# A change to a kernel

A Trainium2 kernel in raw Bass. Each change is traced through the code before it is run; then its result is given, and at the end why.

## The inputs

From the reference program:

~~~python
kernel_name = 'mk_recurrent_d1_jaxref_r2_12dc44'
~~~

The reference program's inputs, by name, type and shape:

~~~text
L0_attn_x: float32 [4, 1024, 1024]
L0_attn_qkv_w: float32 [3072, 1024]
L0_attn_qkv_norm_w: float32 [1024]
L0_attn_proj_w: float32 [1024, 1024]
L0_attn_proj_norm_w: float32 [1024]
L0_attn_norm_w: float32 [1024]
L0_attn_s: float32 [16]
L0_ffn_weight: float32 [1024, 1024]
L0_ffn_bias: float32 [1024]
~~~

## The kernel

This version passes the check below. Parts that the changes do not touch are left out, as marked.

~~~python
from contextlib import ExitStack
import concourse.bass as bass
from concourse import mybir
ALU = mybir.AluOpType
ACT = mybir.ActivationFunctionType
AX_X = mybir.AxisListType.X
F32 = mybir.dt.float32
F32R = mybir.dt.float32r
F16 = mybir.dt.float16
F8 = mybir.dt.float8e4
P = 128
BANK = 512
T = 128
CHUNKS = 2
BT = CHUNKS * T
LN_EPS = 1e-5
NORM_EPS = 1e-6
F32_EPS = 2.0 ** -23
QKV_CLIP = 1e-5
FFN_EPS = 1e-10
MAGIC = 1.5 * 2.0 ** 23
Y_SCALE = 2.0 ** 10
FFN, QKV, PROJ = 0, 1, 2
DMA = 16
def numbered(events):
    return {event: n + 1 for n, event in enumerate(events)}
def program(nc, x, qkv_w, qkv_norm_w, proj_w, proj_norm_w, norm_w, decay, ffn_w, ffn_b, out):
    batch, seq, C = x.shape
    H = decay.shape[0]
    D = C // H
    NCB = C // P
    HALF = C // BANK
    CPH = NCB // HALF
    NB = batch * seq // BT
    NCHUNK = seq // T
    assert 2 * D == P and T == P and C == HALF * BANK and seq % BT == 0 and HALF == CHUNKS == 2
    PR = NCB
    x_rows = x.rearrange("b n c -> (b n) c")
    out_rows = out.rearrange("b n c -> (b n) c")
    with ExitStack() as ctx:
        def sb(name, shape, dt=F32):
            return ctx.enter_context(nc.sbuf_tensor(name, shape, dt))
        def ps(name, shape):
            return ctx.enter_context(nc.psum_tensor(name, shape, F32))
        def sem(name):
            return ctx.enter_context(nc.semaphore(name))
# ... lines 47 to 55 left out
        gate = sb("gate", [P, CHUNKS, C])
        Q_OFF, K_OFF = 0, PR * BT
        V_OFF = K_OFF + PR * BT
        QL_OFF = V_OFF + CHUNKS * C
        ST_OFF = QL_OFF + 2 * C
        SM_OFF = ST_OFF + 2 * PR * P
        SQ_OFF = SM_OFF + H * T
        PJ_OFF = SQ_OFF + 2 * PR * T
        OH_OFF = PJ_OFF + NCB * C
        OL_OFF = OH_OFF + CHUNKS * C
        RAW = (OL_OFF + CHUNKS * C) // C
        with nc.sbuf_tensor("raw", [P, RAW, C], F32) as raw:
# ... lines 68 to 81 left out
        mask = sb("mask", [P, 2, PR, T])
        lam_q = sb("lam_q", [P, PR, T])
        bias = sb("bias", [P, C])
        ident = sb("ident", [P, P])
        lam_k = sb("lam_k", [P, H])
        lam_T = sb("lam_T", [P, PR])
        s_tok = sb("s_tok", [P, H])
        s_pair = sb("s_pair", [P, PR])
        cols = sb("cols", [P, 3, NCB])
        peak = sb("peak", [P, 4])
        mean_sq = sb("mean_sq", [P, P])
        neg_magic = sb("neg_magic", [P, 1])
        to_end = sb("to_end", [P, 1])
# ... lines 95 to 99 left out
        ln = sb("ln", [P, 4, 24])
        og = sb("og", [P, 2, 4])
        junk = xt[:, 1, 0, :]
        diff = sq_sum[:, 0, 0, :]
        t_row = sq_sum[:, 0, 1, :]
        NG = 3
        ring = ps("ring", [P, NG, BANK])
        score_ps = ps("score_ps", [P, 2, CPH, T])
        o_ps = ps("o_ps", [P, 2, CPH, T])
        kv_ps = ps("kv_ps", [P, PR, D])
        turn_banks = [both[:, k, :, :].rearrange("p r t -> p (r t)") for both in (score_ps, o_ps) for k in range(2)]
        s_cols = [sem(f"cols_loaded{i}") for i in range(3)]
        s_bias, s_stok = sem("bias_loaded"), sem("s_tok_loaded")
        s_spair = [sem(f"s_pair_loaded{e}") for e in range(2)]
        s_ident, s_iota, s_cut = sem("ident_made"), sem("iotas_made"), sem("mask_cut")
        s_state0 = sem("state_zeroed")
        s_ones, s_peak, s_peak_all = sem("constants_set"), sem("peak_taken"), sem("peak_of_all")
        s_cols_made, s_neg, s_tables = sem("cols_made"), sem("decay_negated"), sem("tables_made")
        s_w = [sem(f"w_loaded{i}") for i in range(RAW)]
        s_abs_dve, s_abs_act = sem("w_abs_dve"), sem("w_abs_act")
# ... lines 120 to 136 left out
        def chunk(i, c):
            return i * CHUNKS + c
        def is_first(g):
            return g % NCHUNK == 0
        def is_last(g):
            return g % NCHUNK == NCHUNK - 1
        def passes_on(g):
            return g - g // NCHUNK
        def takes_over(g):
            return g - (g + NCHUNK - 1) // NCHUNK
        def of_half(i, c, h):
            return chunk(i, c) * HALF + h + 1
        QKV_TILES = 3 * NCB
# ... lines 150 to 155 left out
        ffn_loads = [("ffn", t) for t in range(NCB)]
        qkv_loads = [("qkv", t) for t in (*range(6, QKV_TILES), *range(6))]
        proj_loads = [("proj", t) for t in range(NCB)]
# ... lines 159 to 165 left out
        TURNED = len(turn_n)
        proj_units = [(a, b) for b in range(NCB // 2) for a in range(b + 1)]
        proj_banks = [bank for a, b in proj_units for bank in ([(a, b), (b, a)] if a != b else [(a, b)])]
        proj_n = {bank: TURNED + n + 1 for n, bank in enumerate(proj_banks)}
        TURNED_ALL = TURNED + len(proj_banks)
        sum_act = numbered(ffn_loads[1::2] + qkv_loads[1::2])
        sum_dve = numbered(ffn_loads[0::2] + qkv_loads[0::2] + proj_loads)
        sum_col = {key: n for n, key in enumerate(ffn_loads + proj_loads + qkv_loads)}
        N_MEAN = (NCB, QKV_TILES, NCB)
        FIRST = (0, 2 * NCB, NCB)
        CLIP = (0.0, QKV_CLIP, QKV_CLIP)
        means = [FFN, QKV, PROJ]
        tot_at = {which: n + 1 for n, which in enumerate(means)}
        SCALE_AT = {FFN: 0, QKV: 4, PROJ: 9}
        INV_FFN, FFN_SCALED, INV_QKV, ALPHA, INV_PROJ = 3, 4, 7, 9, 12
        ring_uses = [("y", 0, 0, 0), ("y", 0, 0, 1), ("mean", FFN), ("y", 0, 1, 0), ("y", 0, 1, 1)]
        ring_uses += [("ffn", 0, c, h) for c in range(CHUNKS) for h in range(HALF)] + [("mean", QKV)]
        ring_uses += [("qk", 0, j) for j in range(PR)]
        ring_uses += [("v", 0, 0, 0), ("mean", PROJ), ("v", 0, 0, 1), ("v", 0, 1, 0), ("v", 0, 1, 1)]
        for i in range(NB):
            if i > 0:
                for j in range(PR):
# ... lines 188 to 193 left out
            for c in range(CHUNKS):
# ... lines 195 to 199 left out
                    ring_uses.append(("ffn", i, c, 1))
                if c == 0:
                    for h in range(HALF):
                        ring_uses += [("y", i + 1, 0, h)] * (i + 1 < NB) + [("v", i, 1, h)] * (i > 0)
                else:
                    ring_uses.append(("total", i, 0))
                    ring_uses += [("y", i + 1, 1, h) for h in range(HALF) if i + 1 < NB]
# ... lines 207 to 209 left out
        def bank_of(*use):
            return ring_n[use] % NG
# ... lines 212 to 228 left out
        def emptied_before(*use):
            n = ring_n[use]
            return emptied(ring_uses[n - NG]) if n >= NG else None
        def over_tokens(col, n):
            return col.unsqueeze(2).to_broadcast([P, col.shape[1], n])
        def tensor_program(pe):
            def free_bank(*use):
                if (by := emptied_before(*use)) is not None:
                    pe.wait_ge(*by)
                return bank_of(*use)
            def mean(which):
                b = free_bank("mean", which)
                if which == FFN:
                    pe.wait_ge(s_ones, 6)
                pe.wait_ge(s_tot, tot_at[which])
                pe.matmul(ring[:, b, 0:1], mean_sq[:, :], wtot[:, which:which + 1],
                          start=True, stop=True).then_inc(s_tot_ps, 1)
            def turn_weights(kind, t):
                pe.wait_ge(s_round, round_n[kind, t])
                for half in range(HALF):
                    n = turn_n[kind, t, half]
                    if n > 4:
                        pe.wait_ge(s_wout, n - 4)
                    for j in range(CPH):
                        cb = half * CPH + j
                        ins = pe.transpose(turn_banks[n % 4][:, j * P:(j + 1) * P],
                                           raw[:, slot_of[kind, t], cb * P:(cb + 1) * P], ident[:, :])
                    ins.then_inc(s_turned, 1)
            def turn_proj(a, b):
                n = proj_n[a, b]
                pe.wait_ge(s_round, round_n["proj", 2 * a + 1])
                pe.wait_ge(s_wout, n - 4)
                for cb in range(2):
                    for t in range(2):
                        ins = pe.transpose(turn_banks[n % 4][:, (2 * cb + t) * P:(2 * cb + t + 1) * P],
                                           raw[:, slot_of["proj", 2 * a + t], (2 * b + cb) * P:(2 * b + cb + 1) * P],
                                           ident[:, :])
                ins.then_inc(s_turned, 1)
            def turn_y(i, c, half):
                pe.wait_ge(s_y, chunk(i, c) + 1)
                if (i, c, half) == (0, 0, 0):
                    pe.wait_ge(s_ident, 2)
                b = free_bank("y", i, c, half)
                for j in range(CPH):
                    cb = half * CPH + j
                    ins = pe.transpose(ring[:, b, j * P:(j + 1) * P], y[:, cb * P:(cb + 1) * P], ident[:, :])
                ins.then_inc(s_yt, 1)
            def ffn(i, c, half):
                ts = slice(c * T, (c + 1) * T)
                cs = slice(half * BANK, (half + 1) * BANK)
# ... lines 279 to 287 left out
            def project_qk(i, j):
                if i == 0:
                    pe.wait_ge(s_wout, turn_n["qkv", 2 * j + 1, 1])
                if j == 0:
                    pe.wait_ge(s_blo, of_half(i, 1, 1))
                b = free_bank("qk", i, j)
                for e in range(2):
                    o = (2 * j + e) * P
                    for cb in range(NCB):
                        for part in (b_hi, b_lo):
                            ins = pe.matmul(ring[:, b, e * BT:(e + 1) * BT], qkv_q[:, cb, o:o + P], part[:, cb, :],
                                            start=(cb == 0 and part is b_hi), stop=(cb == NCB - 1 and part is b_lo))
                ins.then_inc(s_qk, 1)
            def project_v(i, c, half):
                ts = slice(c * T, (c + 1) * T)
                cs = slice(half * BANK, (half + 1) * BANK)
                if i == 0 and c == 0:
                    pe.wait_ge(s_wout, turn_n["qkv", 2 * NCB + (half + 1) * CPH - 1, 1])
                b = free_bank("v", i, c, half)
                for cb in range(NCB):
                    for part in (b_hi, b_lo):
                        ins = pe.matmul(ring[:, b, :], part[:, cb, ts],
                                        qkv_q[:, cb, 2 * C + half * BANK:2 * C + (half + 1) * BANK],
                                        start=(cb == 0 and part is b_hi), stop=(cb == NCB - 1 and part is b_lo))
                ins.then_inc(s_vps, 1)
# ... lines 313 to 329 left out
            def turn_k(i, c):
                for half in range(HALF):
                    b = free_bank("k", i, c, half)
                    for j in range(CPH):
                        ins = pe.transpose(ring[:, b, j * P:(j + 1) * P], k_t[:, half * CPH + j, c * T:(c + 1) * T],
                                           ident[:, :])
                    ins.then_inc(s_kt, 1)
# ... lines 337 to 374 left out
            def output_scale(i, c):
                pe.wait_ge(s_red, chunk(i, c) + 1)
                b = free_bank("total", i, c)
                for kind in range(2):
                    ins = pe.matmul(ring[:, b, kind:kind + 1], sq_sum[:, c, kind, :], mean_w[:, :],
                                    start=True, stop=True)
                ins.then_inc(s_sqt, 1)
            def project_out(i, c, half):
                cs = slice(half * BANK, (half + 1) * BANK)
                pe.wait_ge(s_olo, PR * (chunk(i, c) + 1))
                b = free_bank("proj", i, c, half)
                for cb in range(NCB):
                    for part in (o_hi, o_lo):
                        ins = pe.matmul(ring[:, b, :], part[:, c, cb, :], proj_q[:, cb, cs],
                                        start=(cb == 0 and part is o_hi), stop=(cb == NCB - 1 and part is o_lo))
                ins.then_inc(s_pr, 1)
            def attention(i, c):
# ... lines 392 to 410 left out
                if c == 0:
                    for half in range(HALF):
                        if more:
                            turn_y(i + 1, 0, half)
                        if i > 0:
                            project_v(i, 1, half)
                else:
                    project_out(i, 0, 0)
                    project_out(i, 0, 1)
            turn_y(0, 0, 0)
            turn_y(0, 0, 1)
            mean(FFN)
            turn_y(0, 1, 0)
# ... lines 424 to 432 left out
            for j in range(PR):
                for t in range(3 * (j + 1), min(3 * (j + 2), QKV_TILES)):
                    turn_weights("qkv", t)
                project_qk(0, j)
            project_v(0, 0, 0)
            mean(PROJ)
            project_v(0, 0, 1)
            for n, (a, b) in enumerate(proj_banks):
                if n in (4, 8):
                    project_v(0, 1, n // 4 - 1)
                turn_proj(a, b)
            for i in range(NB):
                if i > 0:
# ... lines 446 to 458 left out
        def vector_program(dve):
            def sum_rows(key):
                col = sum_col[key]
                dve.wait_ge(s_w[slot_of[key]], loaded_at[key])
                dve.tensor_reduce(wsum[:, col:col + 1], raw[:, slot_of[key], :], AX_X, ALU.add,
                                  apply_absolute_value=True).then_inc(s_abs_dve, 1)
            def mean(which):
                first, n, at = FIRST[which], N_MEAN[which], SCALE_AT[which]
                dve.wait_ge(s_abs_dve, sum_dve[{FFN: ffn_loads[-2], QKV: qkv_loads[-2], PROJ: proj_loads[-1]}[which]])
                if which != PROJ:
                    dve.wait_ge(s_abs_act, sum_act[{FFN: ffn_loads[-1], QKV: qkv_loads[-1]}[which]])
                dve.tensor_reduce(wtot[:, which:which + 1], wsum[:, first:first + n], AX_X,
                                  ALU.add).then_inc(s_tot, 1)
                scale, inv = wscale[:, 2 * which:2 * which + 1], wscale[:, 2 * which + 1:2 * which + 2]
                dve.wait_ge(s_tot_ps, tot_at[which])
                dve.tensor_scalar(scale, ring[:, bank_of("mean", which), 0:1], 1.0 / (n * P), CLIP[which],
                                  ALU.mult, ALU.max).then_inc(s_scale, 1)
                dve.wait_ge(s_scale, at + 1)
                dve.tensor_scalar(inv, scale, FFN_EPS if which == FFN else 0.0, None, ALU.add).then_inc(s_scale, 1)
                dve.wait_ge(s_scale, at + 2)
                dve.reciprocal(inv, inv).then_inc(s_scale, 1)
            def round_weights(key):
                which = {"ffn": FFN, "qkv": QKV, "proj": PROJ}[key[0]]
                slot = slot_of[key]
                if round_n[key] in (round_n["ffn", 0], round_n["qkv", 0], round_n["proj", 0]):
                    dve.wait_ge(s_scale, {FFN: INV_FFN, QKV: INV_QKV, PROJ: INV_PROJ}[which])
                dve.wait_ge(s_w[slot], loaded_at[key])
                if key in sum_act:
                    dve.wait_ge(s_abs_act, sum_act[key])
                dve.tensor_scalar(raw[:, slot, :], raw[:, slot, :], wscale[:, 2 * which + 1:2 * which + 2], MAGIC,
                                  ALU.mult, ALU.add).then_inc(s_round, 1)
            def channel_peak():
                dve.wait_ge(s_cols[0], DMA)
                dve.tensor_reduce(peak[:, 0:1], cols[:, 0, :], AX_X, ALU.max,
                                  apply_absolute_value=True).then_inc(s_peak, 1)
            def channel_weights():
                dve.wait_ge(s_peak_all, 1)
                dve.tensor_scalar(peak[:, 2:3], peak[:, 1:2], 1e-30, None, ALU.max).then_inc(s_peak, 1)
                dve.wait_ge(s_peak, 2)
                dve.reciprocal(peak[:, 3:4], peak[:, 2:3]).then_inc(s_peak, 1)
                dve.wait_ge(s_peak, 3)
                dve.tensor_scalar(cols[:, 0, :], cols[:, 0, :], peak[:, 3:4], None, ALU.mult).then_inc(s_cols_made, 1)
            def output_weights():
                dve.wait_ge(s_cols[1], DMA)
                dve.wait_ge(s_cols[2], DMA)
                dve.scalar_tensor_tensor(out=cols[:, 2, :], in0=cols[:, 2, :], scalar=float(D) ** -0.5,
                                         in1=cols[:, 1, :], op0=ALU.mult, op1=ALU.mult).then_inc(s_cols_made, 1)
                dve.wait_ge(s_cols_made, 2)
                dve.tensor_tensor(cols[:, 1, :], cols[:, 1, :], cols[:, 1, :], ALU.mult).then_inc(s_cols_made, 1)
            def negate_decay():
                dve.wait_ge(s_iota, 3)
                dve.tensor_scalar(diff, diff, 0.0, None, ALU.max).then_inc(s_neg, 1)
                dve.wait_ge(s_stok, DMA)
                dve.tensor_scalar(s_tok[:, :], s_tok[:, :], -1.0, None, ALU.mult).then_inc(s_neg, 1)
                dve.wait_ge(s_spair[0], DMA)
                dve.wait_ge(s_spair[1], DMA)
                dve.tensor_scalar(s_pair[:, :], s_pair[:, :], -1.0, None, ALU.mult).then_inc(s_neg, 1)
            def norm_stats(i, c):
                g = chunk(i, c)
                k = ln[:, (i % 2) * CHUNKS + c, :]
                src = xt[:, i % 2, c, :]
                dve.wait_ge(s_x[i % 2][c], DMA * (i // 2 + 1))
                for half in range(HALF):
                    ins = dve.bn_stats(k[:, 6 * half:6 * half + 6], src[:, half * BANK:(half + 1) * BANK])
                ins.then_inc(s_stats, 1)
                dve.wait_ge(s_stats, 2 * g + 1)
                dve.bn_aggr(k[:, 12:14], k[:, 0:12]).then_inc(s_stats, 1)
                var, a, b = k[:, 13:14], k[:, 14:15], k[:, 15:17]
                dve.wait_ge(s_stats, 2 * g + 2)
                dve.tensor_scalar(a, var, LN_EPS, None, ALU.add).then_inc(s_lnvar, 1)
                dve.wait_ge(s_lnvar, 2 * g + 1)
                dve.scalar_tensor_tensor(out=b, in0=a.to_broadcast([P, 2]), scalar=F32_EPS,
                                         in1=var.to_broadcast([P, 2]), op0=ALU.mult, op1=ALU.add).then_inc(s_lnvar, 1)
            def normalise(i, c):
                g = chunk(i, c)
                k = ln[:, (i % 2) * CHUNKS + c, :]
                dve.wait_ge(s_rho, g + 1)
                if g > 0:
                    dve.wait_ge(s_yt, HALF * g)
                dve.tensor_scalar(y[:, :], xt[:, i % 2, c, :], k[:, 12:13], k[:, 20:21],
                                  ALU.subtract, ALU.mult).then_inc(s_y, 1)
            def split_a(i, c, half):
                n = of_half(i, c, half)
                hs, ts = slice(half * CPH, (half + 1) * CPH), slice(c * T, (c + 1) * T)
                bank = ring[:, bank_of("y", i, c, half), :].rearrange("p (j t) -> p j t", j=CPH)
                dve.wait_ge(s_ahi, n)
                if n == 1:
                    dve.wait_ge(s_cols_made, 1)
                if n > 2:
                    dve.wait_ge(s_blo, n - 2)
                dve.tensor_tensor(b_full[:, half, :, :], bank, over_tokens(cols[:, 0, hs], T),
                                  ALU.mult).then_inc(s_bf, 1)
                dve.tensor_tensor(a_lo[:, hs, ts], bank, a_hi[:, hs, ts], ALU.subtract).then_inc(s_alo, 1)
            def split_b(i, c, half):
                hs, ts = slice(half * CPH, (half + 1) * CPH), slice(c * T, (c + 1) * T)
                dve.wait_ge(s_bhi, of_half(i, c, half))
                dve.tensor_tensor(b_lo[:, hs, ts], b_full[:, half, :, :], b_hi[:, hs, ts],
                                  ALU.subtract).then_inc(s_blo, 1)
            def ffn_bias(i, c, half):
                cs = slice(half * BANK, (half + 1) * BANK)
                dve.wait_ge(s_ffn, of_half(i, c, half))
                if half == 0:
                    dve.wait_ge(s_beta, chunk(i, c) + 1)
                    if i > 0:
                        dve.wait_ge(s_add, of_half(i - 1, c, 1))
                if (i, c, half) == (0, 0, 0):
                    dve.wait_ge(s_bias, DMA)
                dve.scalar_tensor_tensor(
                    out=gate[:, c, cs], in0=ring[:, bank_of("ffn", i, c, half), :],
                    scalar=ln[:, (i % 2) * CHUNKS + c, 22:23], in1=bias[:, cs],
                    op0=ALU.mult, op1=ALU.add).then_inc(s_z, 1)
# ... lines 570 to 611 left out
            def split_o(i, c, half):
                g = chunk(i, c)
                k = HALF * g + half
                dve.wait_ge(s_ohi, CPH * (k + 1))
                for j in range(CPH):
                    r = half * CPH + j
                    dve.scalar_tensor_tensor(
                        out=o_lo[:, c, r, :], in0=o_ps[:, k % 2, j, :], scalar=cols[:, 2, r:r + 1],
                        in1=o_hi[:, c, r, :].bitcast(F32), op0=ALU.mult, op1=ALU.subtract).then_inc(s_olo, 1)
# ... lines 621 to 639 left out
            def attention(i, c):
# ... lines 641 to 671 left out
                else:
                    gate_out(i, 0, 0)
                    gate_out(i, 0, 1)
            dve.memset(mean_w[:, :], 1.0 / C).then_inc(s_ones, 1)
            dve.memset(halves[:, 0:2], -0.5).then_inc(s_ones, 1)
            dve.memset(halves[:, 2:3], 0.5).then_inc(s_ones, 1)
            dve.memset(halves[:, 3:4], -0.5).then_inc(s_ones, 1)
            dve.memset(mean_sq[:, :], 1.0 / C).then_inc(s_ones, 1)
            dve.memset(neg_magic[:, :], -MAGIC).then_inc(s_ones, 1)
            channel_peak()
            norm_stats(0, 0)
            norm_stats(0, 1)
            normalise(0, 0)
            channel_weights()
            sum_rows(("ffn", 0))
            sum_rows(("ffn", 2))
            split_a(0, 0, 0)
            split_a(0, 0, 1)
            sum_rows(("ffn", 4))
            split_b(0, 0, 0)
            split_b(0, 0, 1)
            normalise(0, 1)
            sum_rows(("ffn", 6))
            mean(FFN)
            dve.wait_ge(s_scale, INV_FFN)
            dve.tensor_scalar(wscale[:, 6:7], wscale[:, 0:1], 1.0 / Y_SCALE, None, ALU.mult).then_inc(s_scale, 1)
            for key in ffn_loads:
                round_weights(key)
            split_a(0, 1, 0)
            split_a(0, 1, 1)
            split_b(0, 1, 0)
            split_b(0, 1, 1)
            negate_decay()
            output_weights()
            of_qkv = qkv_loads[0::2]
            for key in of_qkv[:5]:
                sum_rows(key)
            ffn_bias(0, 0, 0)
            sum_rows(of_qkv[5])
            ffn_bias(0, 0, 1)
            sum_rows(of_qkv[6])
            sum_rows(of_qkv[7])
            ffn_bias(0, 1, 0)
            sum_rows(of_qkv[8])
            ffn_bias(0, 1, 1)
            for key in of_qkv[9:]:
                sum_rows(key)
            mean(QKV)
            dve.wait_ge(s_scale, INV_QKV)
            dve.tensor_tensor(wscale[:, 8:9], wscale[:, 2:3], peak[:, 2:3], ALU.mult).then_inc(s_scale, 1)
            dve.wait_ge(s_scale, INV_QKV + 1)
            dve.tensor_scalar(wscale[:, 7:8], wscale[:, 8:9], 1.0 / Y_SCALE, None, ALU.mult).then_inc(s_scale, 1)
            for t in range(QKV_TILES):
                round_weights(("qkv", t))
# ... lines 726 to 743 left out
        def scalar_program(act):
            def sum_rows(key):
                col, n = sum_col[key], sum_act[key]
                act.wait_ge(s_w[slot_of[key]], loaded_at[key])
                if n > 1:
                    act.wait_ge(s_abs_act, n - 1)
                act.activation(junk, raw[:, slot_of[key], :], ACT.Abs,
                               accum_out=wsum[:, col:col + 1]).then_inc(s_abs_act, 1)
            def weights_out(kind, t):
                dest = {"ffn": ffn_q, "qkv": qkv_q}[kind]
                for half in range(HALF):
                    n = turn_n[kind, t, half]
                    if n == 1:
                        act.wait_ge(s_ones, 6)
                    act.wait_ge(s_turned, n)
                    act.activation(dest[:, half * CPH:(half + 1) * CPH, t * P:(t + 1) * P],
                                   turn_banks[n % 4].rearrange("p (j o) -> p j o", j=CPH),
                                   ACT.Sign, bias=neg_magic[:, 0:1], saturate=False).then_inc(s_wout, 1)
            def proj_out(a, b):
                act.wait_ge(s_turned, max(proj_n[a, b], proj_n[b, a]))
                act.activation(proj_q[:, 2 * b:2 * b + 2, 2 * a * P:(2 * a + 2) * P],
                               turn_banks[proj_n[a, b] % 4].rearrange("p (j o) -> p j o", j=2),
                               ACT.Sign, bias=neg_magic[:, 0:1]).then_inc(s_wout, 1)
            def decay_tables():
                act.wait_ge(s_neg, 3)
                act.wait_ge(s_iota, 3)
                act.activation(lam_T[:, :], s_pair[:, :], ACT.Exp, scale=float(T)).then_inc(s_tables, 1)
                act.activation(lam_k[:, :], s_tok[:, :], ACT.Exp, scale=to_end[:, 0:1]).then_inc(s_tables, 1)
                for r in range(PR):
                    for h in (2 * r, 2 * r + 1):
                        act.activation(mask[:, h % 2, r, :], diff, ACT.Exp, scale=s_tok[:, h:h + 1]).then_inc(s_tables, 1)
                    act.activation(lam_q[:, r, :], t_row, ACT.Exp, scale=s_pair[:, r:r + 1]).then_inc(s_tables, 1)
            def high_a(i, c, half):
                hs, ts = slice(half * CPH, (half + 1) * CPH), slice(c * T, (c + 1) * T)
                bank = ring[:, bank_of("y", i, c, half), :].rearrange("p (j t) -> p j t", j=CPH)
                act.wait_ge(s_yt, of_half(i, c, half))
                if i > 0:
                    act.wait_ge(s_ffn, of_half(i - 1, c, 1))
                act.activation(a_hi[:, hs, ts], bank, ACT.Copy).then_inc(s_ahi, 1)
            def high_b(i, c, half):
                hs, ts = slice(half * CPH, (half + 1) * CPH), slice(c * T, (c + 1) * T)
                act.wait_ge(s_bf, of_half(i, c, half))
                if i > 0:
                    act.wait_ge(s_vps, of_half(i - 1, c, 1))
                act.activation(b_hi[:, hs, ts], b_full[:, half, :, :], ACT.Copy).then_inc(s_bhi, 1)
            def silu(i, c, half):
                n = of_half(i, c, half)
                cs = slice(half * BANK, (half + 1) * BANK)
                act.wait_ge(s_z, n)
                act.activation(gate[:, c, cs], gate[:, c, cs], ACT.Silu).then_inc(s_gate, 1)
            def qk_out(i, j):
                b = bank_of("qk", i, j)
                act.wait_ge(s_qk, PR * i + j + 1)
                if i == 0 and j == 0:
                    act.wait_ge(s_scale, ALPHA)
                bank = ring[:, b, :].rearrange("p (r t) -> p r t", r=2)
                if j in (0, CPH) and i > 0:
                    act.wait_ge(s_sc, HALF * chunk(i, 0))
                if j < CPH:
                    r = 2 * j
                    if i == 0:
                        act.wait_ge(s_turned, turn_n["qkv", (Q_OFF + r * BT) // C, 1])
                    elif j == 0:
                        act.wait_ge(s_ql, HALF * takes_over(chunk(i, 0)))
                    act.activation(q_t[:, r:r + 2, :], bank, ACT.Copy, scale=wscale[:, 7:8]).then_inc(s_q, 1)
                else:
                    r = 2 * j - PR
                    if i == 0:
                        act.wait_ge(s_turned, turn_n["qkv", (K_OFF + r * BT) // C, 1])
                    elif j == CPH:
                        act.wait_ge(s_kt, HALF * passes_on(chunk(i, 0)))
                    act.activation(k_t[:, r:r + 2, :], bank, ACT.Copy, scale=wscale[:, 7:8]).then_inc(s_k, 1)
            def v_out(i, c, half):
                act.wait_ge(s_vps, of_half(i, c, half))
                if i == 0:
                    act.wait_ge(s_turned, turn_n["qkv", V_OFF // C + c, 1])
                if i > 0 and half == 0:
                    act.wait_ge(s_o, HALF * (chunk(i - 1, c) + 1))
                act.activation(v_tok[:, c, half * BANK:(half + 1) * BANK], ring[:, bank_of("v", i, c, half), :],
                               ACT.Copy, scale=wscale[:, 7:8]).then_inc(s_v, 1)
            def take_o(i, c, half):
                g = chunk(i, c)
# ... lines 826 to 840 left out
            def attention(i, c):
# ... lines 842 to 852 left out
                if c == 0:
                    for half in range(HALF):
                        if more:
                            high_a(i + 1, 0, half)
                            high_b(i + 1, 0, half)
                        if i > 0:
                            v_out(i, 1, half)
            for n, w in enumerate((qkv_norm_w, norm_w, proj_norm_w)):
                act.dma_start(cols[:, n, :], w.rearrange("(a p) -> p a", p=P),
                              allow_slow_non_contiguous=True).then_inc(s_cols[n], DMA)
            act.dma_start(s_tok[:, :], decay.partition_broadcast(P)).then_inc(s_stok, DMA)
            by_side = decay.rearrange("(r e) -> e r", e=2)
            for e in range(2):
                act.dma_start(s_pair[e * D:(e + 1) * D, :], by_side[e].partition_broadcast(D),
                              allow_slow_non_contiguous=True).then_inc(s_spair[e], DMA)
            act.dma_start(bias[:, :], ffn_b.partition_broadcast(P)).then_inc(s_bias, DMA)
            sum_rows(("ffn", 1))
            high_a(0, 0, 0)
            high_a(0, 0, 1)
            sum_rows(("ffn", 3))
            high_b(0, 0, 0)
            high_b(0, 0, 1)
            sum_rows(("ffn", 5))
            sum_rows(("ffn", 7))
            high_a(0, 1, 0)
            high_a(0, 1, 1)
            of_qkv = qkv_loads[1::2]
            for t in range(NCB):
                weights_out("ffn", t)
                if t in (1, 3):
                    high_b(0, 1, t // 2)
                if t >= 4:
                    sum_rows(of_qkv[t - 4])
            decay_tables()
            for n, key in enumerate(of_qkv[4:]):
                sum_rows(key)
                if n in (1, 3, 5, 7):
                    silu(0, n // 4, n // 2 % 2)
            for t in range(3):
                weights_out("qkv", t)
            for j in range(PR):
                for t in range(3 * (j + 1), min(3 * (j + 2), QKV_TILES)):
                    weights_out("qkv", t)
                qk_out(0, j)
            v_out(0, 0, 0)
            v_out(0, 0, 1)
            for n, (a, b) in enumerate(proj_banks):
                if n in (5, 9):
                    v_out(0, 1, n // 4 - 1)
                proj_out(a, b)
            for i in range(NB):
                if i > 0:
                    for j in range(PR):
                        qk_out(i, j)
# ... lines 907 to 910 left out
        def gpsimd_program(pool):
            def norm_scale(i, c):
                g = chunk(i, c)
                k = ln[:, (i % 2) * CHUNKS + c, :]
                if g == 0:
                    pool.wait_ge(s_ones, 4)
                pool.wait_ge(s_lnvar, 2 * g + 2)
                pool.tensor_tensor(k[:, 17:20], k[:, 14:17], halves[:, 0:3], ALU.pow).then_inc(s_rms, 1)
                pool.wait_ge(s_rms, g + 1)
                pool.tensor_scalar(k[:, 20:21], k[:, 18:19], Y_SCALE, None, ALU.mult).then_inc(s_rho, 1)
                pool.tensor_tensor(k[:, 21:22], k[:, 17:18], k[:, 19:20], ALU.mult).then_inc(s_amp, 1)
                if i > 0:
                    ffn_scale(i, c)
            def ffn_scale(i, c):
                g = chunk(i, c)
                k = ln[:, (i % 2) * CHUNKS + c, :]
                if g == 0:
                    pool.wait_ge(s_scale, FFN_SCALED)
                pool.wait_ge(s_amp, g + 1)
                pool.tensor_tensor(k[:, 22:23], k[:, 21:22], wscale[:, 6:7], ALU.mult).then_inc(s_beta, 1)
# ... lines 931 to 979 left out
            def add_out(i, c, half):
                cs = slice(half * BANK, (half + 1) * BANK)
                o = xt[:, i % 2, c, cs]
                pool.wait_ge(s_m, of_half(i, c, half))
                pool.tensor_tensor(o, o, gate[:, c, cs], ALU.add).then_inc(s_add, 1)
# ... lines 985 to 1002 left out
            pool.affine_select(out=ident[:, :], in_=ident[:, :], compare_op=ALU.not_equal, fill=1.0, base=0,
                               pattern=[[-1, P]], channel_multiplier=1).then_inc(s_ident, 1)
            pool.iota(diff, pattern=[[1, T]], base=0, channel_multiplier=-1,
                      allow_small_or_imprecise_dtypes=True).then_inc(s_iota, 1)
            pool.iota(t_row, pattern=[[1, T]], base=0, channel_multiplier=0,
                      allow_small_or_imprecise_dtypes=True).then_inc(s_iota, 1)
            pool.iota(to_end[:, :], pattern=[[1, 1]], base=T, channel_multiplier=-1,
                      allow_small_or_imprecise_dtypes=True).then_inc(s_iota, 1)
            pool.wait_ge(s_peak, 1)
            pool.partition_all_reduce(peak[:, 1:2], peak[:, 0:1], P, bass.bass_isa.ReduceOp.max).then_inc(s_peak_all, 1)
            norm_scale(0, 0)
            norm_scale(0, 1)
            ffn_scale(0, 0)
            ffn_scale(0, 1)
            pool.wait_ge(s_tables, 2 + 3 * PR)
            pool.affine_select(out=mask[:, :, :, :], in_=mask[:, :, :, :], compare_op=ALU.is_ge, fill=0.0, base=0,
                               pattern=[[0, 2], [0, PR], [1, T]], channel_multiplier=-1).then_inc(s_cut, 1)
# ... lines 1020 to 1036 left out
            def load_weights(kind, t):
                slot, last = slot_of[kind, t], last_in_slot[kind, t]
                if last is not None:
                    sync.wait_ge(s_turned, turn_n[last[0], last[1], 1])
                w = {"ffn": ffn_w, "qkv": qkv_w, "proj": proj_w}[kind]
                sync.dma_start(raw[:, slot, :], w[t * P:(t + 1) * P, :]).then_inc(s_w[slot], DMA)
            def load_x(i, c):
                row = (i * CHUNKS + c) * T
                if i >= 2:
                    sync.wait_ge(s_out[i % 2][c], DMA * (i // 2))
                sync.dma_start(xt[:, i % 2, c, :], x_rows[row:row + T, :]).then_inc(s_x[i % 2][c], DMA)
            def store(i, c):
                row = (i * CHUNKS + c) * T
                sync.wait_ge(s_add, of_half(i, c, 1))
                sync.dma_start(out_rows[row:row + T, :], xt[:, i % 2, c, :]).then_inc(s_out[i % 2][c], DMA)
                if i + 2 < NB:
                    load_x(i + 2, c)
# ... lines 1054 to 1075 left out
_INS = ["L0_attn_x", "L0_attn_qkv_w", "L0_attn_qkv_norm_w", "L0_attn_proj_w", "L0_attn_proj_norm_w",
        "L0_attn_norm_w", "L0_attn_s", "L0_ffn_weight", "L0_ffn_bias"]
def kernel(**inputs):
# ... lines 1079 to 1083 left out
    for name in _INS:
        a = np.ascontiguousarray(inputs[name])
        arrays[f"in_{name}"] = a
        args.append(nc.dram_tensor(f"in_{name}", a.shape, mybir.dt.from_np(a.dtype), kind="ExternalInput").ap())
    shape = arrays["in_L0_attn_x"].shape
    args.append(nc.dram_tensor("out_0", shape, F32, kind="ExternalOutput").ap())
# ... lines 1090 to 1093 left out
~~~

## The check

Each version is built for the chip and then run in the instruction-level simulator with its race detector on. The run must end, and the outputs must be finite and agree with the reference within bounds. A version can fail by a data race, a semaphore race, a deadlock, NaN or inf, wrong values, a read of memory that it has not written, or a refusal by the build. The simulator fills memory that was never written with NaN and refuses most reads of bytes that still belong to an earlier tile. The race detector takes semaphore waits and drains, with what follows from them, as order. Queue order serves between TensorE's matmuls and transposes, except in the row-tile case below; on another engine it does not order a compute instruction's write after an earlier compute instruction's read, whatever the distance. It also counts as data races, when nothing orders them, two engines on one PSUM bank and 32-partition quadrant, reads included; two matmuls from different row tiles of one tiling mode into one bank and quadrant; and two Pool instructions in which different Q7 cores both read or both write the same 16 partitions, the cores being counted from each operand's start partition. A wait on an engine's compute instruction covers its earlier compute instructions. Most reads of SBUF or PSUM bytes last written under another tensor's name are refused, padding included.

## Change 1, to the kernel above

~~~diff
--- before.py
+++ after.py
@@ -88,6 +88,7 @@
         s_tok = sb("s_tok", [P, H])
         s_pair = sb("s_pair", [P, PR])
         cols = sb("cols", [P, 3, NCB])
+        col_rows = sb("col_rows", [3 * NCB, P])
         peak = sb("peak", [P, 4])
         mean_sq = sb("mean_sq", [P, P])
         neg_magic = sb("neg_magic", [P, 1])
@@ -100,6 +101,7 @@
         ln = sb("ln", [P, 4, 24])
         og = sb("og", [P, 2, 4])
         junk = xt[:, 1, 0, :]
+        norm_row = gate[:, 1, :]
         diff = sq_sum[:, 0, 0, :]
         t_row = sq_sum[:, 0, 1, :]
         NG = 3
@@ -109,11 +111,11 @@
         kv_ps = ps("kv_ps", [P, PR, D])
         turn_banks = [both[:, k, :, :].rearrange("p r t -> p (r t)") for both in (score_ps, o_ps) for k in range(2)]
         s_cols = [sem(f"cols_loaded{i}") for i in range(3)]
-        s_bias, s_stok = sem("bias_loaded"), sem("s_tok_loaded")
-        s_spair = [sem(f"s_pair_loaded{e}") for e in range(2)]
+        s_bias, s_stok, s_row = sem("bias_loaded"), sem("s_tok_loaded"), sem("norm_row_loaded")
+        s_cols_ps, s_cols_in = sem("cols_turned"), sem("cols_taken")
         s_ident, s_iota, s_cut = sem("ident_made"), sem("iotas_made"), sem("mask_cut")
         s_state0 = sem("state_zeroed")
-        s_ones, s_peak, s_peak_all = sem("constants_set"), sem("peak_taken"), sem("peak_of_all")
+        s_ones, s_peak = sem("constants_set"), sem("peak_taken")
         s_cols_made, s_neg, s_tables = sem("cols_made"), sem("decay_negated"), sem("tables_made")
         s_w = [sem(f"w_loaded{i}") for i in range(RAW)]
         s_abs_dve, s_abs_act = sem("w_abs_dve"), sem("w_abs_act")
@@ -168,8 +170,10 @@
         proj_banks = [bank for a, b in proj_units for bank in ([(a, b), (b, a)] if a != b else [(a, b)])]
         proj_n = {bank: TURNED + n + 1 for n, bank in enumerate(proj_banks)}
         TURNED_ALL = TURNED + len(proj_banks)
-        sum_act = numbered(ffn_loads[1::2] + qkv_loads[1::2])
-        sum_dve = numbered(ffn_loads[0::2] + qkv_loads[0::2] + proj_loads)
+        qkv_act = [key for n, key in enumerate(qkv_loads) if n % 2 or n in (8, 16)]
+        qkv_dve = [key for key in qkv_loads if key not in qkv_act]
+        sum_act = numbered(ffn_loads[1::2] + qkv_act)
+        sum_dve = numbered(ffn_loads[0::2] + qkv_dve + proj_loads)
         sum_col = {key: n for n, key in enumerate(ffn_loads + proj_loads + qkv_loads)}
         N_MEAN = (NCB, QKV_TILES, NCB)
         FIRST = (0, 2 * NCB, NCB)
@@ -180,8 +184,8 @@
         INV_FFN, FFN_SCALED, INV_QKV, ALPHA, INV_PROJ = 3, 4, 7, 9, 12
         ring_uses = [("y", 0, 0, 0), ("y", 0, 0, 1), ("mean", FFN), ("y", 0, 1, 0), ("y", 0, 1, 1)]
         ring_uses += [("ffn", 0, c, h) for c in range(CHUNKS) for h in range(HALF)] + [("mean", QKV)]
-        ring_uses += [("qk", 0, j) for j in range(PR)]
-        ring_uses += [("v", 0, 0, 0), ("mean", PROJ), ("v", 0, 0, 1), ("v", 0, 1, 0), ("v", 0, 1, 1)]
+        ring_uses += [("qk", 0, j) for j in range(PR - 1)] + [("mean", PROJ), ("qk", 0, PR - 1)]
+        ring_uses += [("v", 0, 0, 0), ("v", 0, 0, 1)]
         for i in range(NB):
             if i > 0:
                 for j in range(PR):
@@ -200,7 +204,7 @@
                     ring_uses.append(("ffn", i, c, 1))
                 if c == 0:
                     for h in range(HALF):
-                        ring_uses += [("y", i + 1, 0, h)] * (i + 1 < NB) + [("v", i, 1, h)] * (i > 0)
+                        ring_uses += [("y", i + 1, 0, h)] * (i + 1 < NB) + [("v", i, 1, h)]
                 else:
                     ring_uses.append(("total", i, 0))
                     ring_uses += [("y", i + 1, 1, h) for h in range(HALF) if i + 1 < NB]
@@ -243,6 +247,11 @@
                 pe.wait_ge(s_tot, tot_at[which])
                 pe.matmul(ring[:, b, 0:1], mean_sq[:, :], wtot[:, which:which + 1],
                           start=True, stop=True).then_inc(s_tot_ps, 1)
+            def turn_columns():
+                pe.wait_ge(s_ident, 2)
+                for n in range(3):
+                    pe.wait_ge(s_cols[n], DMA)
+                pe.transpose(kv_ps[:, 0, 0:3 * NCB], col_rows[:, :], ident[0:3 * NCB, 0:3 * NCB]).then_inc(s_cols_ps, 1)
             def turn_weights(kind, t):
                 pe.wait_ge(s_round, round_n[kind, t])
                 for half in range(HALF):
@@ -266,8 +275,6 @@
                 ins.then_inc(s_turned, 1)
             def turn_y(i, c, half):
                 pe.wait_ge(s_y, chunk(i, c) + 1)
-                if (i, c, half) == (0, 0, 0):
-                    pe.wait_ge(s_ident, 2)
                 b = free_bank("y", i, c, half)
                 for j in range(CPH):
                     cb = half * CPH + j
@@ -412,11 +419,11 @@
                     for half in range(HALF):
                         if more:
                             turn_y(i + 1, 0, half)
-                        if i > 0:
-                            project_v(i, 1, half)
+                        project_v(i, 1, half)
                 else:
                     project_out(i, 0, 0)
                     project_out(i, 0, 1)
+            turn_columns()
             turn_y(0, 0, 0)
             turn_y(0, 0, 1)
             mean(FFN)
@@ -433,13 +440,12 @@
             for j in range(PR):
                 for t in range(3 * (j + 1), min(3 * (j + 2), QKV_TILES)):
                     turn_weights("qkv", t)
+                if j == PR - 1:
+                    mean(PROJ)
                 project_qk(0, j)
-            project_v(0, 0, 0)
-            mean(PROJ)
-            project_v(0, 0, 1)
             for n, (a, b) in enumerate(proj_banks):
-                if n in (4, 8):
-                    project_v(0, 1, n // 4 - 1)
+                if n in (4, 10):
+                    project_v(0, 0, n // 10)
                 turn_proj(a, b)
             for i in range(NB):
                 if i > 0:
@@ -464,9 +470,9 @@
                                   apply_absolute_value=True).then_inc(s_abs_dve, 1)
             def mean(which):
                 first, n, at = FIRST[which], N_MEAN[which], SCALE_AT[which]
-                dve.wait_ge(s_abs_dve, sum_dve[{FFN: ffn_loads[-2], QKV: qkv_loads[-2], PROJ: proj_loads[-1]}[which]])
+                dve.wait_ge(s_abs_dve, sum_dve[{FFN: ffn_loads[-2], QKV: qkv_dve[-1], PROJ: proj_loads[-1]}[which]])
                 if which != PROJ:
-                    dve.wait_ge(s_abs_act, sum_act[{FFN: ffn_loads[-1], QKV: qkv_loads[-1]}[which]])
+                    dve.wait_ge(s_abs_act, sum_act[{FFN: ffn_loads[-1], QKV: qkv_act[-1]}[which]])
                 dve.tensor_reduce(wtot[:, which:which + 1], wsum[:, first:first + n], AX_X,
                                   ALU.add).then_inc(s_tot, 1)
                 scale, inv = wscale[:, 2 * which:2 * which + 1], wscale[:, 2 * which + 1:2 * which + 2]
@@ -487,20 +493,19 @@
                     dve.wait_ge(s_abs_act, sum_act[key])
                 dve.tensor_scalar(raw[:, slot, :], raw[:, slot, :], wscale[:, 2 * which + 1:2 * which + 2], MAGIC,
                                   ALU.mult, ALU.add).then_inc(s_round, 1)
-            def channel_peak():
-                dve.wait_ge(s_cols[0], DMA)
-                dve.tensor_reduce(peak[:, 0:1], cols[:, 0, :], AX_X, ALU.max,
-                                  apply_absolute_value=True).then_inc(s_peak, 1)
             def channel_weights():
-                dve.wait_ge(s_peak_all, 1)
+                dve.wait_ge(s_cols_ps, 1)
+                dve.tensor_copy(cols[:, :, :].rearrange("p n a -> p (n a)"), kv_ps[:, 0, 0:3 * NCB]).then_inc(s_cols_in, 1)
+                dve.wait_ge(s_row, DMA)
+                dve.tensor_reduce(peak[:, 1:2], norm_row, AX_X, ALU.max, apply_absolute_value=True).then_inc(s_peak, 1)
+                dve.wait_ge(s_peak, 1)
                 dve.tensor_scalar(peak[:, 2:3], peak[:, 1:2], 1e-30, None, ALU.max).then_inc(s_peak, 1)
                 dve.wait_ge(s_peak, 2)
                 dve.reciprocal(peak[:, 3:4], peak[:, 2:3]).then_inc(s_peak, 1)
                 dve.wait_ge(s_peak, 3)
+                dve.wait_ge(s_cols_in, 1)
                 dve.tensor_scalar(cols[:, 0, :], cols[:, 0, :], peak[:, 3:4], None, ALU.mult).then_inc(s_cols_made, 1)
             def output_weights():
-                dve.wait_ge(s_cols[1], DMA)
-                dve.wait_ge(s_cols[2], DMA)
                 dve.scalar_tensor_tensor(out=cols[:, 2, :], in0=cols[:, 2, :], scalar=float(D) ** -0.5,
                                          in1=cols[:, 1, :], op0=ALU.mult, op1=ALU.mult).then_inc(s_cols_made, 1)
                 dve.wait_ge(s_cols_made, 2)
@@ -509,10 +514,11 @@
                 dve.wait_ge(s_iota, 3)
                 dve.tensor_scalar(diff, diff, 0.0, None, ALU.max).then_inc(s_neg, 1)
                 dve.wait_ge(s_stok, DMA)
+                by_side = s_tok[:, :].rearrange("p (r e) -> p e r", e=2)
+                for e in range(2):
+                    rows = slice(e * D, (e + 1) * D)
+                    dve.tensor_scalar(s_pair[rows, :], by_side[rows, e, :], -1.0, None, ALU.mult).then_inc(s_neg, 1)
                 dve.tensor_scalar(s_tok[:, :], s_tok[:, :], -1.0, None, ALU.mult).then_inc(s_neg, 1)
-                dve.wait_ge(s_spair[0], DMA)
-                dve.wait_ge(s_spair[1], DMA)
-                dve.tensor_scalar(s_pair[:, :], s_pair[:, :], -1.0, None, ALU.mult).then_inc(s_neg, 1)
             def norm_stats(i, c):
                 g = chunk(i, c)
                 k = ln[:, (i % 2) * CHUNKS + c, :]
@@ -678,44 +684,36 @@
             dve.memset(halves[:, 3:4], -0.5).then_inc(s_ones, 1)
             dve.memset(mean_sq[:, :], 1.0 / C).then_inc(s_ones, 1)
             dve.memset(neg_magic[:, :], -MAGIC).then_inc(s_ones, 1)
-            channel_peak()
             norm_stats(0, 0)
             norm_stats(0, 1)
+            sum_rows(("ffn", 0))
             normalise(0, 0)
+            sum_rows(("ffn", 2))
             channel_weights()
-            sum_rows(("ffn", 0))
-            sum_rows(("ffn", 2))
             split_a(0, 0, 0)
             split_a(0, 0, 1)
+            normalise(0, 1)
             sum_rows(("ffn", 4))
-            split_b(0, 0, 0)
-            split_b(0, 0, 1)
-            normalise(0, 1)
             sum_rows(("ffn", 6))
             mean(FFN)
             dve.wait_ge(s_scale, INV_FFN)
             dve.tensor_scalar(wscale[:, 6:7], wscale[:, 0:1], 1.0 / Y_SCALE, None, ALU.mult).then_inc(s_scale, 1)
             for key in ffn_loads:
                 round_weights(key)
+            split_b(0, 0, 0)
+            split_b(0, 0, 1)
             split_a(0, 1, 0)
             split_a(0, 1, 1)
             split_b(0, 1, 0)
             split_b(0, 1, 1)
             negate_decay()
             output_weights()
-            of_qkv = qkv_loads[0::2]
-            for key in of_qkv[:5]:
+            beside = {qkv_dve[4]: (0, 0), qkv_dve[6]: (0, 1), qkv_dve[8]: (1, 0)}
+            for key in qkv_dve:
                 sum_rows(key)
-            ffn_bias(0, 0, 0)
-            sum_rows(of_qkv[5])
-            ffn_bias(0, 0, 1)
-            sum_rows(of_qkv[6])
-            sum_rows(of_qkv[7])
-            ffn_bias(0, 1, 0)
-            sum_rows(of_qkv[8])
+                if key in beside:
+                    ffn_bias(0, *beside[key])
             ffn_bias(0, 1, 1)
-            for key in of_qkv[9:]:
-                sum_rows(key)
             mean(QKV)
             dve.wait_ge(s_scale, INV_QKV)
             dve.tensor_tensor(wscale[:, 8:9], wscale[:, 2:3], peak[:, 2:3], ALU.mult).then_inc(s_scale, 1)
@@ -764,15 +762,15 @@
                 act.activation(proj_q[:, 2 * b:2 * b + 2, 2 * a * P:(2 * a + 2) * P],
                                turn_banks[proj_n[a, b] % 4].rearrange("p (j o) -> p j o", j=2),
                                ACT.Sign, bias=neg_magic[:, 0:1]).then_inc(s_wout, 1)
-            def decay_tables():
-                act.wait_ge(s_neg, 3)
-                act.wait_ge(s_iota, 3)
-                act.activation(lam_T[:, :], s_pair[:, :], ACT.Exp, scale=float(T)).then_inc(s_tables, 1)
-                act.activation(lam_k[:, :], s_tok[:, :], ACT.Exp, scale=to_end[:, 0:1]).then_inc(s_tables, 1)
-                for r in range(PR):
-                    for h in (2 * r, 2 * r + 1):
-                        act.activation(mask[:, h % 2, r, :], diff, ACT.Exp, scale=s_tok[:, h:h + 1]).then_inc(s_tables, 1)
-                    act.activation(lam_q[:, r, :], t_row, ACT.Exp, scale=s_pair[:, r:r + 1]).then_inc(s_tables, 1)
+            def decay_tables(r):
+                if r == 0:
+                    act.wait_ge(s_neg, 4)
+                    act.wait_ge(s_iota, 3)
+                    act.activation(lam_T[:, :], s_pair[:, :], ACT.Exp, scale=float(T)).then_inc(s_tables, 1)
+                    act.activation(lam_k[:, :], s_tok[:, :], ACT.Exp, scale=to_end[:, 0:1]).then_inc(s_tables, 1)
+                for h in (2 * r, 2 * r + 1):
+                    act.activation(mask[:, h % 2, r, :], diff, ACT.Exp, scale=s_tok[:, h:h + 1]).then_inc(s_tables, 1)
+                act.activation(lam_q[:, r, :], t_row, ACT.Exp, scale=s_pair[:, r:r + 1]).then_inc(s_tables, 1)
             def high_a(i, c, half):
                 hs, ts = slice(half * CPH, (half + 1) * CPH), slice(c * T, (c + 1) * T)
                 bank = ring[:, bank_of("y", i, c, half), :].rearrange("p (j t) -> p j t", j=CPH)
@@ -815,7 +813,7 @@
                     act.activation(k_t[:, r:r + 2, :], bank, ACT.Copy, scale=wscale[:, 7:8]).then_inc(s_k, 1)
             def v_out(i, c, half):
                 act.wait_ge(s_vps, of_half(i, c, half))
-                if i == 0:
+                if i == 0 and half == 0:
                     act.wait_ge(s_turned, turn_n["qkv", V_OFF // C + c, 1])
                 if i > 0 and half == 0:
                     act.wait_ge(s_o, HALF * (chunk(i - 1, c) + 1))
@@ -855,51 +853,45 @@
                         if more:
                             high_a(i + 1, 0, half)
                             high_b(i + 1, 0, half)
-                        if i > 0:
-                            v_out(i, 1, half)
+                        v_out(i, 1, half)
+            act.dma_start(s_tok[:, :], decay.partition_broadcast(P)).then_inc(s_stok, DMA)
             for n, w in enumerate((qkv_norm_w, norm_w, proj_norm_w)):
-                act.dma_start(cols[:, n, :], w.rearrange("(a p) -> p a", p=P),
-                              allow_slow_non_contiguous=True).then_inc(s_cols[n], DMA)
-            act.dma_start(s_tok[:, :], decay.partition_broadcast(P)).then_inc(s_stok, DMA)
-            by_side = decay.rearrange("(r e) -> e r", e=2)
-            for e in range(2):
-                act.dma_start(s_pair[e * D:(e + 1) * D, :], by_side[e].partition_broadcast(D),
-                              allow_slow_non_contiguous=True).then_inc(s_spair[e], DMA)
+                act.dma_start(col_rows[n * NCB:(n + 1) * NCB, :], w.rearrange("(a p) -> a p", p=P)).then_inc(s_cols[n], DMA)
+            act.dma_start(norm_row, qkv_norm_w.partition_broadcast(P)).then_inc(s_row, DMA)
             act.dma_start(bias[:, :], ffn_b.partition_broadcast(P)).then_inc(s_bias, DMA)
             sum_rows(("ffn", 1))
+            sum_rows(("ffn", 3))
             high_a(0, 0, 0)
             high_a(0, 0, 1)
-            sum_rows(("ffn", 3))
+            sum_rows(("ffn", 5))
+            sum_rows(("ffn", 7))
             high_b(0, 0, 0)
             high_b(0, 0, 1)
-            sum_rows(("ffn", 5))
-            sum_rows(("ffn", 7))
+            sum_rows(qkv_act[0])
             high_a(0, 1, 0)
             high_a(0, 1, 1)
-            of_qkv = qkv_loads[1::2]
             for t in range(NCB):
                 weights_out("ffn", t)
-                if t in (1, 3):
-                    high_b(0, 1, t // 2)
-                if t >= 4:
-                    sum_rows(of_qkv[t - 4])
-            decay_tables()
-            for n, key in enumerate(of_qkv[4:]):
+                if t % 2:
+                    sum_rows(qkv_act[(t + 1) // 2])
+                if t in (4, 6):
+                    high_b(0, 1, t // 2 - 2)
+            for key in qkv_act[5:]:
                 sum_rows(key)
-                if n in (1, 3, 5, 7):
-                    silu(0, n // 4, n // 2 % 2)
             for t in range(3):
                 weights_out("qkv", t)
             for j in range(PR):
                 for t in range(3 * (j + 1), min(3 * (j + 2), QKV_TILES)):
                     weights_out("qkv", t)
+                decay_tables(j)
                 qk_out(0, j)
-            v_out(0, 0, 0)
-            v_out(0, 0, 1)
             for n, (a, b) in enumerate(proj_banks):
-                if n in (5, 9):
-                    v_out(0, 1, n // 4 - 1)
+                if n in (5, 11):
+                    v_out(0, 0, n // 11)
                 proj_out(a, b)
+            for c in range(CHUNKS):
+                for half in range(HALF):
+                    silu(0, c, half)
             for i in range(NB):
                 if i > 0:
                     for j in range(PR):
@@ -1008,8 +1000,6 @@
                       allow_small_or_imprecise_dtypes=True).then_inc(s_iota, 1)
             pool.iota(to_end[:, :], pattern=[[1, 1]], base=T, channel_multiplier=-1,
                       allow_small_or_imprecise_dtypes=True).then_inc(s_iota, 1)
-            pool.wait_ge(s_peak, 1)
-            pool.partition_all_reduce(peak[:, 1:2], peak[:, 0:1], P, bass.bass_isa.ReduceOp.max).then_inc(s_peak_all, 1)
             norm_scale(0, 0)
             norm_scale(0, 1)
             ffn_scale(0, 0)
~~~

### Trace

1. The hunks, in order.
- New SBUF tensor `col_rows` [24, 128]; `norm_row` aliases `gate[:, 1, :]`.
- `s_spair` and `s_peak_all` go; `s_row`, `s_cols_ps`, `s_cols_in` come.
- Row sums are redivided into `qkv_act` and `qkv_dve`.
- `ring_uses`: `("mean", PROJ)` precedes the last `qk`; `("v", 0, 1, h)` moves into the loop.
- `turn_columns` transposes `col_rows` into `kv_ps`; the `s_ident` wait moves there.
- TensorE: `project_v` and `mean(PROJ)` move.
- VectorE `mean` waits are renamed.
- `channel_weights` copies `cols` from PSUM and takes the peak from `norm_row`.
- `output_weights` loses two `s_cols` waits.
- `negate_decay` builds `s_pair` from `s_tok`.
- The VectorE prologue is reordered.
- `decay_tables` runs per `r`, waiting `s_neg` 4.
- `v_out` waits on `s_turned` only for half 0.
- ScalarE DMAs and prologue are reordered; `silu` moves to its end.
- The Pool all-reduce goes.

2. Sizes. `C == HALF * BANK` gives C = 1024, NCB = PR = 8, CPH = 4, D = 64, H = 16, QKV_TILES = 24.

3. `turn_columns`. Three DMAs fill rows 0-7, 8-15 and 16-23 of `col_rows`, with `col_rows[8n+a, p] = w[128a+p]`. TensorE waits on `s_ident` 2 and all three `s_cols` at 16. The input is [24, 128] and the identity [24, 24], both from partition 0; the output is [128, 24] fp32, within the 64 columns of `kv_ps[:, 0, :]`. The copy gives `cols[p, n, a] = w[128a+p]`, the old layout. `dve.wait_ge(s_cols_ps, 1)` orders the copy behind the transpose. Later TensorE writes to `kv_ps` are in lines left out. `turn_y` comes after `turn_columns` on the TensorE queue, so the moved `s_ident` wait still precedes it.

4. Readers of `cols`. Is the scale of `cols[:, 0, :]` ordered after the copy? `dve.wait_ge(s_cols_in, 1)` closes it. That wait stands on the VectorE queue before `output_weights`, so the reads of `cols[:, 1:3]` are covered too. `s_peak` counts 1, 2, 3 for reduce, max, reciprocal, matching the three waits.

5. `norm_row`. The DMA writes `gate[:, 1, :]` under the name `gate`, and `dve.wait_ge(s_row, DMA)` precedes the reduce. Every partition holds the whole vector, so the maximum equals the old all-reduce. Can `ffn_bias(0, 1, 0)` overwrite those bytes before the reduce has read them? `dve.wait_ge(s_peak, 1)` waits on the reduce itself and stands earlier on the same queue; the write is ordered.

6. `negate_decay`, by hand. After `dve.wait_ge(s_stok, DMA)`:
- e = 0: reads `by_side[0:64, 0, :]`, the even columns of `s_tok` on partitions 0-63, writes `s_pair[0:64]`; `s_neg` becomes 2.
- e = 1: reads the odd columns of `s_tok` on partitions 64-127, writes `s_pair[64:128]`; `s_neg` becomes 3.
- next: `dve.tensor_scalar(s_tok[:, :], s_tok[:, :], -1.0, ...)` writes all 16 columns on all 128 partitions; `s_neg` becomes 4.

The operands are legal: starts at partitions 0 and 64, one SBUF input each. In program order the values are right: `s_pair[p, r] = -decay[2r+e]`. `act.wait_ge(s_neg, 4)` matches four increments and covers all of them for ScalarE.

7. Is the in-place write of `s_tok` ordered after the two reads of step 6? The three instructions are adjacent on VectorE. No `wait_ge` lies between the loop and the write; the only waits in the function, `s_iota` 3 and `s_stok` 16, come before the reads. The check states that on an engine other than TensorE queue order does not order a compute instruction's write after an earlier compute instruction's read, whatever the distance. The Trainium skill, VectorE: DVE Perf Modes, says that an instruction that is not held may start before the earlier ones have finished, and that the pipeline DRAIN is no data fence. The old code never read `s_tok` into another tensor on VectorE, because `s_pair` came by its own DMAs. The read by each loop instruction and the write by the last one overlap in bytes and have no semaphore between them: a write-after-read race, present on every schedule that reaches this function.

8. Is `negate_decay` reached, or does something block first? The prologue, by engine:
- VectorE `sum_rows(("ffn", 0))` needs only its load. `normalise(0, 0)` needs `s_rho` 1 from Pool, whose `norm_scale` no longer sits behind `s_peak`. `channel_weights` needs TensorE's first instruction.
- `split_a(0, 0, h)` needs `s_ahi` 1, 2: ScalarE sums ffn 1, 3, then `high_a`, which needs `s_yt` 1, 2 from `turn_y(0, 0, h)`. Met.
- `normalise(0, 1)` needs `s_yt` 2 and `s_rho` 2. Met.
- `mean(FFN)` needs `s_abs_act` 4 (ffn 7), which ScalarE issues with only load waits; TensorE's `mean(FFN)` takes ring use 2.
- `split_b(0, 0, h)` needs `s_bhi` 1, 2; `high_b` needs `s_bf` 1, 2, already given.
- `split_a(0, 1, h)` needs `s_ahi` 3, 4 and `s_blo` 1, 2. ScalarE first does `sum_rows(qkv_act[0])`, tile 7, then `high_a(0, 1, h)`.
- `split_b(0, 1, 0)` needs `high_b(0, 1, 0)` at t = 4, and `split_b(0, 1, 1)` needs t = 6. Before these ScalarE does `weights_out("ffn", 0..6)`, which rest on rounding already issued, and sums of `qkv_act[1..3]`, which are loads 3, 5, 7.

The slot map, the sync program and the TensorE order after `turn_y(0, 1, 0)` are left out. The printed waits form no cycle up to `negate_decay`.

9. Sum split. `qkv_act` takes n = 1, 3, ..., 23 plus 8 and 16: 14 keys; `qkv_dve` has 10. ScalarE sums index 0, then 1-4 at t = 1, 3, 5, 7, then 5-13, in the order `sum_act` numbers them (5 to 18). VectorE sums its ten in order (5 to 14). `mean(QKV)` waits on 14 and 18, the last of each.

10. Ring order. TensorE issues qk 0-6, `mean(PROJ)`, qk 7, then `project_v(0, 0, 0)` at n = 4 and `project_v(0, 0, 1)` at n = 10, as `ring_uses` lists. `proj_units` has 10 entries and `proj_banks` 16, so n = 11 exists and `v_out(0, 0, 1)` follows at 11. `s_vps` still counts (0,0,0), (0,0,1), (0,1,0), (0,1,1). In `v_out` the wait index has no `half`, so the wait at half 0 serves half 1. VectorE's place for `mean(PROJ)` is left out.

11. Tables and `silu`. `s_tables` totals 2 + 3·8 = 26, the value Pool waits for. `silu` still runs in order 1 to 4 behind `s_z`. `col_rows` adds 512 bytes per partition, a small growth.

12. Weighing. Steps 3 to 5 and 9 to 11 close on printed waits. Step 8 shows no printed cycle ahead of `negate_decay`. Step 7 leaves an unordered read and write of `s_tok` on VectorE, certain on every schedule and early in the prologue; it ranks above any later deadlock, which would depend on lines left out. The forecast is a data race on `s_tok`.

Verdict before the run: it fails with a data race (chance of passing: 6 in 100).

### Result

The version failed with a data race.

~~~text
RaceCondition: Single-core race (core 0)
WRITE(s_tok) without proper synchronization with prior op READ(s_tok) which is DVE instruction #54, but this WRITE is only synchronized with DVE instructions through #49.
Prior Instruction I-11419 : DVE TensorScalarPtr wait:S[s_tok_loaded]>=16 out=[dt.float32@s_pair_set:[[8, 64], [1, 8]]] in=[dt.float32@s_tok_set:[[16, 64], [2, 8]], -1] op0=AluOpType.mult reverse0=False op1=AluOpType.bypass reverse1=False apply_transpose=False is_tensor_scalar_addr=False is_scalar_tensor_tensor=False is_tensor_tensor_scan=False negate_second_output=False  update:S[decay_negated]++1
Current Instruction I-11421 : DVE TensorScalarPtr out=[dt.float32@s_tok_set:[[16, 128], [1, 16]]] in=[dt.float32@s_tok_set:[[16, 128], [1, 16]], -1] op0=AluOpType.mult reverse0=False op1=AluOpType.bypass reverse1=False apply_transpose=False is_tensor_scalar_addr=False is_scalar_tensor_tensor=False is_tensor_tensor_scan=False negate_second_output=False  update:S[decay_negated]++1
~~~

## Trying a fix

Step 7 found this fault. The prior READ is I-11419, the e = 0 copy into `s_pair`; I-11421, the negation of `s_tok`, is covered only through DVE #49, short of #54. Waiting for `s_neg` 3 supplies the order for both reads; no other printed place shows this slip.

~~~diff
--- before.py
+++ after.py
@@ -519,4 +519,5 @@
                     rows = slice(e * D, (e + 1) * D)
                     dve.tensor_scalar(s_pair[rows, :], by_side[rows, e, :], -1.0, None, ALU.mult).then_inc(s_neg, 1)
+                dve.wait_ge(s_neg, 3)
                 dve.tensor_scalar(s_tok[:, :], s_tok[:, :], -1.0, None, ALU.mult).then_inc(s_neg, 1)
             def norm_stats(i, c):
~~~

`s_neg` counts 1 for `diff` and 2 and 3 for the two `s_pair` halves, all issued before the new wait, so it can be met and both reads are finished before `s_tok` is overwritten. ScalarE still sees four increments. No memory or semaphore is added. The remaining risk is a second fault that this race hid, most likely in the moved ring uses or the left-out lines that read them; the printed waits show none. Chance of passing: 82 in 100.

The patched version passed the check.

The pass confirms that the wait for `s_neg` 3 removes the race and that no second fault stood behind it in the simulator; the patched version was not run on a chip. The patch cures the fault that the check names: both counted reads must precede the write. It keeps the rest of the change.

## Why change 1 failed

The check's rule decides: outside TensorE, queue order does not order a compute instruction's write after an earlier compute instruction's read. Before the change `s_pair` came by its own DMAs, so `dve.wait_ge(s_stok, DMA)` sufficed.

Harm on a chip is not settled. By the model of held instructions in the Trainium skill, VectorE: DVE Perf Modes, the write waits until every earlier VectorE instruction has finished, since its input starts in another quadrant than the e = 1 input. Under that model the patch adds no order that the chip lacked; it puts the order into a semaphore, which the check counts.

The trace in hindsight. The forecast was right. Step 7 decided it, with the `s_neg` counts of step 6, but one support of step 7 does not apply here: it cites what the page says of an instruction that is not held, while by that page's model this write is held. The check's rule alone carries the step. Step 8 says that ScalarE issues the sum of ffn 7 with only load waits; `sum_rows` also waits on `s_abs_act` n - 1, and the two `high_a(0, 0, h)` calls with their `s_yt` waits stand ahead of it on the queue. Those waits are met, so the step's outcome holds.

Steps 3, 8 and 10 rested in part on left-out lines: later writes to `kv_ps`, the slot map and sync program, and the place of VectorE's `mean(PROJ)`. The patched version differs by one wait only, so in the simulator those doubts are settled: no deadlock, no ring mismatch, no race on `kv_ps` or `norm_row`.

To carry over. When a change makes an engine other than TensorE read a tensor and later write the same bytes, check that a semaphore wait that covers the last reader, directly or through what follows from it, or a drain stands between the read and the write.
